# Two attention stages, softmax cross attention and routed experts over one activation

A Trainium2 kernel in raw Bass, and a series of changes to it. Each change is traced through the code, then its result is given.

Four stages update the activation `X` in SBUF: attention with a context `C`, gated attention, softmax attention against keys split into bf16 parts, and a top-4 mixture of 64 experts with overflow tiles and a shared hidden layer. Each stage opens its own stack of SBUF and PSUM tensors and releases it at its end, while `X`, `C`, `ident` and `half` stay allocated throughout. Inside a stage every engine has its own instruction queue, and counting semaphores order producers and consumers, with two-slot buffers indexed by `b % 2`, `n % 2` or `m % 2`. `link` makes the vector or pool queue wait for its own last instruction. DMAs add 16 per transfer, and `sources_left` waits at the start of `stage_c` for transfers still reading `stage_b` buffers.

## The inputs

The reference program's inputs, by name, type and shape:

~~~text
x: float32 [8, 128, 256]
ctx_2048: float32 [8, 128, 256]
L0_xattn_theta_w: float32 [64, 128]
L0_xattn_theta_b: float32 [64]
L0_xattn_phi_w: float32 [64, 128]
L0_xattn_phi_b: float32 [64]
L0_xattn_g_w: float32 [64, 128]
L0_xattn_g_b: float32 [64]
L0_xattn_ln_gamma: float32 [64, 256]
L0_xattn_ln_beta: float32 [64, 256]
L0_xattn_out_w: float32 [128, 64]
L0_xattn_out_b: float32 [128]
L0_ffn_conv_w: float32 [256, 2]
L0_ffn_Wq: float32 [256, 128]
L0_ffn_Wk: float32 [256, 128]
L0_ffn_Wv: float32 [256, 256]
L0_ffn_Wg: float32 [256, 256]
L0_ffn_router_w: float32 [16, 16, 2]
L0_ffn_Wout: float32 [256, 256]
L1_xattn_gamma: float32 []
L1_ffn_router_w: float32 [256, 64]
L1_ffn_router_bias: float32 [64]
L1_ffn_wg: float32 [64, 256, 64]
L1_ffn_wu: float32 [64, 256, 64]
L1_ffn_wd: float32 [64, 64, 256]
L1_ffn_swg: float32 [2, 256, 256]
L1_ffn_swu: float32 [2, 256, 256]
L1_ffn_swd: float32 [2, 256, 256]
~~~

## The kernel

This version passes the check below. Parts that the changes do not touch are left out, as marked.

~~~python
import numpy as np
import concourse.bass as bass
from concourse import mybir
from contextlib import ExitStack
F32 = mybir.dt.float32
BF16 = mybir.dt.bfloat16
ALU = mybir.AluOpType
ACT = mybir.ActivationFunctionType
X_AXIS = mybir.AxisListType.X
P = 128
NB = 8
T = 256
EPS = 1e-5
QPART = (0, 1, 2, 0, 1, 0)
KPART = (0, 0, 0, 1, 1, 2)
N_EXPERT = 64
OVER_TILES = 32
N_TILES = N_EXPERT + OVER_TILES
class Shared:
    pass
def stage_a(nc, shared, x, ctx_in, theta_wT, phi_wT, g_wT, out_wT2, col_consts, gamma2, beta2):
    stack = ExitStack()
    with stack:
        def sb(name, shape, dt=F32):
            return stack.enter_context(nc.sbuf_tensor(name, shape, dt))
        sem = shared.sem
        NP = NB // 2
# ... lines 28 to 61 left out
        PS = [stack.enter_context(nc.psum_tensor(f"ps{i}", [P, 512], F32)) for i in range(8)]
# ... lines 63 to 96 left out
        def _(sp):
            sp.dma_start(X[:, 0:2, :], x[0:2].rearrange("b p t -> p b t")).then_inc(sx, 16)
            sp.dma_start(X[:, 2:NB, :], x[2:NB].rearrange("b p t -> p b t")).then_inc(sx, 16)
            sp.wait_ge(s_ks, 3 * NP)
            for h in range(8):
                sp.dma_start(shared.kd[:, :, :, h, :].rearrange("d j b t -> d (j b) t"), ksp[16 * h:16 * h + 16, :, :, :].rearrange("p j b t -> p (j b) t")).then_inc(shared.s_kd, 16)
        @block.gpsimd
        def _(pool):
            pool.memset(ident[:, :], 0.0).then_inc(s_id, 1)
            pool.memset(blk64[:, :], 0.0).then_inc(s_id, 1)
            pool.memset(half[:, :], -0.5).then_inc(s_id, 1)
            pool.wait_ge(s_id, 3)
            pool.affine_select(out=ident[:, :], in_=ident[:, :], compare_op=ALU.not_equal, fill=1.0, base=0,
                               pattern=[[-1, P]], channel_multiplier=1).then_inc(s_id, 1)
            pool.wait_ge(s_id, 4)
            pool.memset(blk64[0:64, 0:64], 1.0 / 64).then_inc(s_id, 1)
            pool.wait_ge(s_id, 5)
            pool.memset(blk64[64:128, 64:128], 1.0 / 64).then_inc(s_id, 1)
            pool.wait_ge(s_id, 6)
            pool.wait_ge(s_mv, 1)
            pool.tensor_tensor(rstd[:, :], vare[:, :], half[:, 0:NB], ALU.pow).then_inc(s_rstd, 1)
            for i in range(NP):
                bs = slice(2 * i, 2 * i + 2)
                pool.wait_ge(sc_, 16)
                pool.tensor_copy(ksp[:, 0, bs, :], C[:, bs, :]).then_inc(s_ks, 1)
                pool.wait_ge(s_ks, 3 * i + 1)
                pool.tensor_tensor(kr[:, :, :], C[:, bs, :], ksp[:, 0, bs, :], ALU.subtract).then_inc(s_kr, 1)
                pool.wait_ge(s_kr, i + 1)
                pool.tensor_copy(ksp[:, 1, bs, :], kr[:, :, :]).then_inc(s_ks, 1)
                pool.wait_ge(s_ks, 3 * i + 2)
                pool.tensor_tensor(ksp[:, 2, bs, :], kr[:, :, :], ksp[:, 1, bs, :], ALU.subtract).then_inc(s_ks, 1)
                pool.wait_ge(s_ks, 3 * i + 3)
                pool.wait_ge(s_tv, i + 1)
                pool.tensor_tensor(trs[:, :], tm[:, 3:4], half[:, 0:1], ALU.pow).then_inc(s_tr, 1)
                pool.wait_ge(s_h1, i + 1)
                pool.tensor_tensor(h2[:, :], h1[:, :], gamma[:, :], ALU.mult).then_inc(s_h2, 1)
                pool.wait_ge(s_h2, i + 1)
                pool.tensor_tensor(h3[:, :], h2[:, :], beta[:, :], ALU.add).then_inc(s_h3, 1)
                pool.wait_ge(s_xa, i + 1)
                pool.wait_ge(sc_, 16)
                pool.tensor_tensor(X[:, 2 * i:2 * i + 2, :], xa[:, :, :], C[:, 2 * i:2 * i + 2, :], ALU.add).then_inc(s_x1, 1)
        @block.scalar
        def _(act):
# ... lines 140 to 173 left out
        def _(dve):
            n = [0]
            def link(ins):
                n[0] += 1
                ins.then_inc(s_dv, 1)
                dve.wait_ge(s_dv, n[0])
# ... lines 180 to 185 left out
            link(last)
            nc.vector.tensor_scalar(vare[:, :], mv[:, :, 1], EPS, None, ALU.add).then_inc(s_mv, 1)
            dve.wait_ge(s_rstd, 1)
            def xnorm(i):
# ... lines 190 to 216 left out
            def back(i):
# ... lines 218 to 223 left out
                link(nc.vector.tensor_tensor(tm[:, 0:1], tmv[:, 0:1], tmv[:, 0:1], ALU.mult))
                nc.vector.tensor_tensor(te[:, 1:2], tm[:, 0:1], tmv[:, 1:2], ALU.add).then_inc(s_te, 1)
                dve.wait_ge(s_st, i + 1)
                link(nc.vector.tensor_copy(tm[:, 1:3], PS[6][:, T:T + 2]))
                link(nc.vector.tensor_tensor(tm[:, 0:1], tm[:, 1:2], tm[:, 1:2], ALU.mult))
                link(nc.vector.tensor_tensor(tm[:, 0:1], tm[:, 2:3], tm[:, 0:1], ALU.subtract))
                nc.vector.tensor_scalar(tm[:, 3:4], tm[:, 0:1], EPS, None, ALU.add).then_inc(s_tv, 1)
                dve.wait_ge(s_tr, i + 1)
                if i:
# ... lines 233 to 237 left out
                nc.vector.scalar_tensor_tensor(xa[:, :, :], PS[7][:, :].rearrange("p (b t) -> p b t", b=2), outb,
                                               X[:, 2 * i:2 * i + 2, :], ALU.add, ALU.add).then_inc(s_xa, 1)
            xnorm(0)
            for i in range(NP + 1):
# ... lines 242 to 311 left out
def stage_b(nc, shared, conv_cols, w_qg, w_kv, rw, rot, w_out):
    stack = ExitStack()
    with stack:
        def sb(name, shape, dt=F32):
            return stack.enter_context(nc.sbuf_tensor(name, shape, dt))
        sem = shared.sem
        X, ident, half = shared.X, shared.ident, shared.half
        L, H, DK, DV = NB, 16, 8, 16
        NG = L // 2
# ... lines 321 to 339 left out
        XT = sb("b_XT", [P, 2, L + 1, P])
# ... lines 341 to 343 left out
        Q = sb("b_Q", [P, L, P])
        G = sb("b_G", [P, L, T])
        D = sb("b_D", [P, L, H])
        KV = sb("b_KV", [P, L, 384])
# ... lines 348 to 351 left out
        QR = sb("b_QR", [P, L, P])
        KR = sb("b_KR", [P, L, P])
# ... lines 354 to 363 left out
        AC = sb("b_AC", [P, L, L, H])
        prod = sb("b_prod", [P, 2, L * P])
        S = sb("b_S", [P, 2, L * H])
        S2 = sb("b_S2", [P, 2, L * H])
        W = sb("b_W", [P, 2, L * T])
        O = sb("b_O", [P, L, T])
# ... lines 370 to 376 left out
        PS = [stack.enter_context(nc.psum_tensor(f"b_ps{i}", [P, 512], F32)) for i in range(8)]
# ... lines 378 to 392 left out
        def _(sp):
            sp.dma_start(cw[:, :, :], conv_cols).then_inc(s_cw, 16)
            sp.dma_start(wa[:, :, 0:384], w_qg.rearrange("(c p) n -> p c n", p=P)).then_inc(s_w, 16)
            sp.dma_start(wb[:, :, :], w_kv.rearrange("(c p) n -> p c n", p=P)).then_inc(s_w, 16)
            sp.dma_start(rws[:, :, :, :], rw.partition_broadcast(P)).then_inc(s_rw, 16)
            sp.dma_start(trig[:, :, :, :], rot.partition_broadcast(P)).then_inc(s_tg, 16)
            sp.dma_start(wo[:, :, :], w_out.rearrange("(c p) n -> p c n", p=P)).then_inc(s_wo, 16)
            sp.wait_ge(shared.s_kd, 16 * 8)
            for j, part in enumerate(KPART):
                sp.dma_start(shared.KS[16 * j:16 * (j + 1), :, :, :], shared.kd[:, part, :, :, :]).then_inc(shared.s_kin, 16)
            sp.wait_ge(s_one3, 1)
            sp.dma_start(shared.KS[96:99, :, :, :].rearrange("j b h t -> j b (h t)"), one3[:, :].unsqueeze(1).broadcast_to([3, NB, 8 * T])).then_inc(shared.s_kin, 16)
            sp.wait_ge(s_z, 1)
            per = N_TILES // 6
            for j, rows in [(j, shared.XG) for j in range(6)] + [(4, shared.YD), (5, shared.YD)]:
                sp.dma_start(rows[P * per * j:P * per * (j + 1), :].rearrange("(p t) d -> p t d", p=P), zeros[:, :].unsqueeze(1).broadcast_to([P, per, T])).then_inc(shared.s_zeroed, 16)
        @block.gpsimd
        def _(pool):
            n = [0]
            def link(ins):
                n[0] += 1
                ins.then_inc(s_pl, 1)
                pool.wait_ge(s_pl, n[0])
# ... lines 416 to 424 left out
            pool.wait_ge(s_mv, 1)
            pool.tensor_tensor(rstd[:, :], vare[:, :], half[:, 0:L], ALU.pow).then_inc(s_rstd, 1)
            pool.wait_ge(s_tg, 16)
            def rot_k(g):
# ... lines 429 to 438 left out
                link(pool.tensor_tensor(t5[:, :, :, 1, :], k5[:, :, :, 0, :], sin, ALU.mult))
                pool.tensor_tensor(KR[:, ls, :], r1k[:, :, :], r2k[:, :, :], ALU.add).then_inc(s_kr, 1)
                pool.wait_ge(s_kr, g + 1)
            def prod_qk(l):
# ... lines 443 to 447 left out
            def gate(g):
                pool.wait_ge(s_ve, g + 1)
                pool.tensor_tensor(vr[:, :], ve[:, :], half[:, 0:4 * H], ALU.pow).then_inc(s_vr, 1)
                if g:
                    pool.wait_ge(s_on, g)
                pool.tensor_tensor(og[:, :, :], O[:, 4 * g:4 * g + 4, :], G[:, 4 * g:4 * g + 4, :], ALU.mult).then_inc(s_og, 1)
# ... lines 454 to 463 left out
        def _(act):
            for g in range(NG + 1):
                if g < NG:
                    act.wait_ge(s_t, g + 1)
                    for c in range(2):
                        last = nc.scalar.copy(XT[:, c, 1 + 2 * g:3 + 2 * g, :], PS[c][:, 0:256].rearrange("p (l b) -> p l b", l=2))
                    last.then_inc(s_xt, 1)
                    act.wait_ge(s_y, g + 1)
                    if g >= 2:
                        act.wait_ge(s_p, 2 * (g - 1))
                    nc.scalar.activation(xc[:, g % 2, :, :, :], y[:, :, :, :], ACT.Silu).then_inc(s_xc, 1)
                if g > 0:
                    for l in (2 * g - 2, 2 * g - 1):
                        act.wait_ge(s_p, l + 1)
                        bank = PS[2 + 2 * (l % 2)]
                        nc.scalar.activation(Q[:, l, :], bank[:, 0:P], ACT.Silu)
                        nc.scalar.activation(G[:, l, :], bank[:, P:P + T], ACT.Silu)
                        nc.scalar.copy(D[:, l, :], bank[:, 384:400]).then_inc(s_qgd, 1)
            act.wait_ge(s_abs, 1)
            nc.scalar.activation(sg[:, :, :], absd[:, :, :], ACT.Sigmoid).then_inc(s_sg, 1)
            for g in range(2):
                act.wait_ge(s_O, 4 * (g + 1))
                if g:
                    act.wait_ge(s_ve, g)
                nc.scalar.activation(sq[:, :, :], O[:, 4 * g:4 * g + 4, :], ACT.Square).then_inc(s_sq, 1)
                for j in range(4):
                    l = 4 * g + j
                    act.wait_ge(s_ot, l + 1)
                    if l >= 2:
                        act.wait_ge(s_y2, l - 1)
                    nc.scalar.copy(oT[:, l % 2, 0:T], PS[l % 2][:, 0:T]).then_inc(s_ots, 1)
        @block.vector
        def _(dve):
            n = [0]
            def link(ins):
                n[0] += 1
                ins.then_inc(s_dv, 1)
                dve.wait_ge(s_dv, n[0])
# ... lines 502 to 506 left out
            link(last)
            nc.vector.tensor_scalar(vare[:, :], mv[:, :, 1], EPS, None, ALU.add).then_inc(s_mv, 1)
            dve.wait_ge(s_rw, 16)
            link(nc.vector.tensor_tensor(rwd[:, :, :], rws[:, :, :, 1], rws[:, :, :, 0], ALU.subtract))
# ... lines 511 to 540 left out
            def take_kv(l):
                dve.wait_ge(s_p, l + 1)
                nc.vector.tensor_copy(KV[:, l, :], PS[3 + 2 * (l % 2)][:, 0:384]).then_inc(s_kv, 1)
# ... lines 544 to 554 left out
            for g in range(2):
# ... lines 556 to 565 left out
                link(nc.vector.tensor_tensor(t5[:, :, :, 1, :], q5[:, :, :, 0, :], sin, ALU.mult))
                nc.vector.tensor_tensor(QR[:, ls, :], r1[:, :, :], r2[:, :, :], ALU.add).then_inc(s_qr, 1)
                dve.wait_ge(s_qr, g + 1)
            nc.vector.scalar_tensor_tensor(absd[:, :, :], D[:, :, :], -1.0, D[:, :, :], ALU.mult, ALU.max).then_inc(s_abs, 1)
# ... lines 570 to 595 left out
            def head_norm(g):
# ... lines 597 to 599 left out
                link(nc.vector.reduce_sum(vs[:, :], sq[:, :, :].rearrange("p l (h d) -> p (l h) d", h=H), X_AXIS))
                nc.vector.tensor_scalar(ve[:, :], vs[:, :], 1.0 / DV, EPS, ALU.mult, ALU.add).then_inc(s_ve, 1)
            def scale(g):
                dve.wait_ge(s_vr, g + 1)
                dve.wait_ge(s_og, g + 1)
                nc.vector.tensor_tensor(on[:, g, :, :].rearrange("p l (h d) -> p (l h) d", h=H), og[:, :, :].rearrange("p l (h d) -> p (l h) d", h=H),
                                        vr[:, :].unsqueeze(2).broadcast_to([P, 4 * H, DV]), ALU.mult).then_inc(s_on, 1)
            def residual(l):
                dve.wait_ge(s_y2, l + 1)
                nc.vector.tensor_tensor(X[:, l, :], PS[2 + l % 2][:, 0:T], X[:, l, :], ALU.add).then_inc(s_x2, 1)
            for l in range(4):
                attend(l)
# ... lines 612 to 666 left out
def stage_c(nc, shared, gamma):
    stack = ExitStack()
    with stack:
        def sb(name, shape, dt=F32):
            return stack.enter_context(nc.sbuf_tensor(name, shape, dt))
        sem = shared.sem
        X, C, ident, half = shared.X, shared.C, shared.ident, shared.half
        H, D = 8, 16
        NC = T // P
        ROWS = 6 * D
        GROUPS = ((0, 2), (2, NB))
        gam = sb("c_gamma", [P, 1])
        stats = sb("c_stats", [P, NB, 6])
        mv = sb("c_mv", [P, NB, 2])
        vare = sb("c_vare", [P, NB])
        rstd = sb("c_rstd", [P, NB])
        KS = shared.KS
        VZ = sb("c_VZ", [P, NB, NC, 2, 4, 32])
        OZ = sb("c_OZ", [P, 2, 32])
        xn = sb("c_xn", [P, NB, T])
        qr = sb("c_qr", [P, NB, T])
        qsp = [sb(f"c_qsp{g}", [P, 3, hi - lo, T], BF16) for g, (lo, hi) in enumerate(GROUPS)]
        QS = sb("c_QS", [P, NB, H, T], BF16)
        nm = sb("c_nm", [P, 2, H, NC])
        nmr = sb("c_nmr", [16, P])
        nmT = sb("c_nmT", [16, P])
        nms = sb("c_nms", [16, 2, 3, P], BF16)
        pT = sb("c_pT", [P, 2, NC, H, T])
        pvz = sb("c_pvz_sb", [P, 2, 2 * T])
        rinv = sb("c_rinv", [P, T])
        ret = sb("c_ret", [P, 2, T])
        md = nc.dram_tensor("max_parts", (NB, 16, 3, P), BF16, kind="Internal").ap()
        qd = [nc.dram_tensor(f"q_parts{g}", (D, 3, hi - lo, H, T), BF16, kind="Internal").ap() for g, (lo, hi) in enumerate(GROUPS)]
        PM = [stack.enter_context(nc.psum_tensor(f"c_pm{i}", [P, 512], F32)) for i in range(2)]
        PE2 = [stack.enter_context(nc.psum_tensor(f"c_pe{i}", [P, 1024], F32)) for i in range(2)]
        PVZ = stack.enter_context(nc.psum_tensor("c_pvz", [P, 512], F32))
        PT = stack.enter_context(nc.psum_tensor("c_pt", [P, 512], F32))
        PV, PZ = PVZ[:, 0:T], PVZ[:, T:2 * T]
        s_gam, s_one = sem("c_gamma_in"), sem("c_ones")
        s_mv, s_rstd, s_q = sem("c_mv"), sem("c_rstd"), sem("c_q_split")
        s_qd = [sem(f"c_q_stored{j}") for j in range(2)]
        s_qin = [sem(f"c_q_loaded{j}") for j in range(2)]
        s_vt, s_vz = sem("c_v_transposed"), sem("c_v_sb")
        s_m1, s_mx, s_mt, s_ms = sem("c_scores"), sem("c_max"), sem("c_maxT"), sem("c_max_split")
        s_md, s_mtc, s_min = sem("c_max_stored"), sem("c_maxT_sb"), sem("c_max_loaded")
        s_s2, s_ex, s_pv, s_pvc, s_ret, s_x3 = sem("c_scoresT"), sem("c_exp"), sem("c_pv_done"), sem("c_pvz_copied"), sem("c_ret"), sem("c_x3")
        s_dv, s_pl = sem("c_dve_chain"), sem("c_pool_chain")
        def parts_of_q(eng, g):
            lo, hi = GROUPS[g]
            eng.wait_ge(s_q, g + 1)
            for h in range(H):
                eng.dma_start(qd[g][:, :, :, h, :].rearrange("d j b t -> d (j b) t"), qsp[g][D * h:D * (h + 1), :, :, :].rearrange("p j b t -> p (j b) t")).then_inc(s_qd[g], 16)
            eng.wait_ge(s_qd[g], 16 * H)
            for j, part in enumerate(QPART):
                eng.dma_start(QS[D * j:D * (j + 1), lo:hi, :, :], qd[g][:, part, :, :, :]).then_inc(s_qin[g], 16)
        def sources_left(eng):
            eng.wait_ge(shared.s_kin, 16 * 7)
            eng.wait_ge(shared.s_zeroed, 16 * shared.n_zero_dmas)
        block = stack.enter_context(nc.Block())
        @block.sync
        def _(sp):
            parts_of_q(sp, 0)
            for b in range(NB):
                sp.wait_ge(s_ms, b + 1)
                sp.dma_start(md[b], nms[:, b % 2, :, :]).then_inc(s_md, 16)
                sp.wait_ge(s_md, 16 * (b + 1))
                sp.dma_start(QS[ROWS:ROWS + 3, b, :, :].rearrange("j h (c q) -> j (h c) q", c=NC), md[b].rearrange("r j q -> j r q")).then_inc(s_min, 16)
                sp.wait_ge(s_min, 16 * (b + 1))
        @block.gpsimd
        def _(pool):
            n = [0]
            def link(ins):
                n[0] += 1
                ins.then_inc(s_pl, 1)
                pool.wait_ge(s_pl, n[0])
            sources_left(pool)
            pool.dma_start(gam[:, :], gamma.partition_broadcast(P)).then_inc(s_gam, 16)
            link(pool.memset(OZ[:, :, :], 0.0))
            link(pool.memset(OZ[:, 0, 0:D], 1.0))
            pool.memset(OZ[:, 1, D:2 * D], 1.0).then_inc(s_one, 1)
            pool.wait_ge(s_mv, 1)
            pool.tensor_tensor(rstd[:, :], vare[:, :], half[:, 0:NB], ALU.pow).then_inc(s_rstd, 1)
            pool.memset(VZ[:, :, :, :, :, :], 0.0).then_inc(s_one, 1)
            for b in range(NB):
                pool.wait_ge(s_ret, b + 1)
                pool.tensor_tensor(X[:, b, :], ret[:, b % 2, :], X[:, b, :], ALU.add).then_inc(s_x3, 1)
        @block.scalar
        def _(act):
            parts_of_q(act, 1)
            def take_values(b):
                act.wait_ge(s_pv, b + 1)
                if b >= 2:
                    act.wait_ge(s_ret, b - 1)
                nc.scalar.copy(pvz[:, b % 2, :], PVZ[:, :]).then_inc(s_pvc, 1)
            for b in range(NB):
                for u in range(4):
                    act.wait_ge(s_s2, 4 * b + u + 1)
                    if b >= 2 and u == 0:
                        act.wait_ge(s_pv, b - 1)
                    nc.scalar.activation(pT[:, b % 2, u // 2, 4 * (u % 2):4 * (u % 2) + 4, :], PE2[u % 2][:, :].rearrange("p (h q) -> p h q", h=4),
                                         ACT.Exp, scale=D ** -0.5).then_inc(s_ex, 1)
                if b:
                    take_values(b - 1)
            take_values(NB - 1)
        @block.vector
        def _(dve):
            n = [0]
            def link(ins):
                n[0] += 1
                ins.then_inc(s_dv, 1)
                dve.wait_ge(s_dv, n[0])
            sources_left(dve)
            for b in range(NB):
                last = nc.vector.bn_stats(stats[:, b, :], X[:, b, :])
            link(last)
            for b in range(NB):
                last = nc.vector.bn_aggr(mv[:, b, :], stats[:, b, :])
            link(last)
            nc.vector.tensor_scalar(vare[:, :], mv[:, :, 1], EPS, None, ALU.add).then_inc(s_mv, 1)
            dve.wait_ge(s_rstd, 1)
            for g, (lo, hi) in enumerate(GROUPS):
                for b in range(lo, hi):
                    last = nc.vector.tensor_scalar(xn[:, b, :], X[:, b, :], mv[:, b, 0:1], rstd[:, b:b + 1], ALU.subtract, ALU.mult)
                link(last)
# ... lines 791 to 799 left out
            def split_max(b):
                dve.wait_ge(s_mt, b + 1)
                if b >= 2:
                    dve.wait_ge(s_md, 16 * (b - 1))
                nc.vector.tensor_copy(nmT[:, :], PT[0:16, 0:P]).then_inc(s_mtc, 1)
                dve.wait_ge(s_mtc, b + 1)
                link(nc.vector.tensor_copy(nms[:, b % 2, 0, :], nmT[:, :]))
                link(nc.vector.tensor_tensor(nmr[:, :], nmT[:, :], nms[:, b % 2, 0, :], ALU.subtract))
                link(nc.vector.tensor_copy(nms[:, b % 2, 1, :], nmr[:, :]))
                nc.vector.tensor_tensor(nms[:, b % 2, 2, :], nmr[:, :], nms[:, b % 2, 1, :], ALU.subtract).then_inc(s_ms, 1)
                dve.wait_ge(s_ms, b + 1)
            def finish(b):
                dve.wait_ge(s_pvc, b + 1)
                link(nc.vector.reciprocal(rinv[:, :], pvz[:, b % 2, T:2 * T]))
                if b >= 2:
                    dve.wait_ge(s_x3, b - 1)
                nc.vector.scalar_tensor_tensor(ret[:, b % 2, :], pvz[:, b % 2, 0:T], gam[:, :], rinv[:, :], ALU.mult, ALU.mult).then_inc(s_ret, 1)
                dve.wait_ge(s_ret, b + 1)
            dve.wait_ge(s_one, 2)
            for b in range(NB):
                dve.wait_ge(s_vt, b + 1)
                for a in range(2):
                    last = nc.vector.tensor_copy(VZ[:, b, :, a, :, D * a:D * (a + 1)],
                                                 PM[b % 2][:, 0:T].rearrange("p (c i n) -> p c i n", c=NC, i=4)[:, :, :, D * a:D * (a + 1)])
                last.then_inc(s_vz, 1)
            for h in range(H):
                maxima(0, h)
            split_max(0)
            for h in range(H):
                maxima(1, h)
            dve.wait_ge(s_gam, 16)
# ... lines 831 to 844 left out
        def _(pe):
# ... lines 846 to 876 left out
            def values(b, u):
                c, a = u // 2, u % 2
                if u == 0:
                    pe.wait_ge(s_ex, 4 * (b + 1))
                    if b:
                        pe.wait_ge(s_pvc, b)
                for out_, w in ((PV, VZ[:, b, c, a, :, :]), (PZ, None)):
                    for i in range(4):
# ... lines 885 to 904 left out
def stage_d(nc, shared, w_router, router_bias, w_gate, w_up, w_down, out):
    stack = ExitStack()
    with stack:
        def sb(name, shape, dt=F32):
            return stack.enter_context(nc.sbuf_tensor(name, shape, dt))
        sem = shared.sem
        X, ident, half, XG = shared.X, shared.ident, shared.half, shared.XG
        E, F, K = N_EXPERT, 64, 4
        I32, U32 = mybir.dt.int32, mybir.dt.uint32
        FW = w_gate.shape[1]
        NG = E // 4
        NOG = OVER_TILES // 4
        NSH = (FW - E * F) // P
        NPAIR = NB * K
        WG = sb("d_WG", [P, 2, FW])
        WU = sb("d_WU", [P, 2, FW])
        WD = sb("d_WD", [P, FW // P, T])
        wr = sb("d_wr", [P, 2, E])
        bias = sb("d_bias", [P, E])
        iota = sb("d_iota", [P, E])
        iotai = sb("d_iotai", [P, E], I32)
        base_a = sb("d_base_a", [P, E])
        base_ba = sb("d_base_ba", [P, E])
        steps = sb("d_steps", [P, 7])
        tiles_row = sb("d_tiles_row", [1, OVER_TILES])
# ... lines 930 to 936 left out
        XN = sb("d_XN", [P, NB, T])
        XT = sb("d_XT", [P, 2, NB, P])
# ... lines 939 to 941 left out
        topi = sb("d_topi", [P, NB, 8], U32)
        topf = sb("d_topf", [P, NB, 8])
        oh = sb("d_oh", [P, NB, K, E], BF16)
        mask = sb("d_mask", [P, NB, E], BF16)
        nmx = sb("d_nmx", [P, NB])
        cnt = sb("d_cnt", [P, E])
        cmp7 = sb("d_cmp7", [P, 7, E])
        over = sb("d_over", [P, E])
        pref = sb("d_pref", [P, E])
        expf = sb("d_expf", [P, E])
        dba = sb("d_dba", [P, E])
        slot = sb("d_slot", [P, NB, E])
        scr = sb("d_scr", [P, NB, K, E])
        slotk = sb("d_slotk", [P, NPAIR])
        slots = sb("d_slots", [P, NPAIR], U32)
        wk = sb("d_wk", [P, NB, K])
        den = sb("d_den", [P, NB])
        rden = sb("d_rden", [P, NB])
        wt = sb("d_wt", [P, NB, K])
        eid = sb("d_eid", [1, OVER_TILES + 1])
        eidi = sb("d_eidi", [1, OVER_TILES + 1], I32)
        sgs = sb("d_sgs", [P, 2, 512])
        hs = sb("d_hs", [P, NSH, 512])
        xg = sb("d_xg", [P, 3, 4, T])
        xgT = sb("d_xgT", [P, 2, 2, 4, P])
# ... lines 967 to 969 left out
        ysb = XT[:, :, :, :].rearrange("p c (t u) n -> p c t (u n)", u=2)
        xgo = hs[:, 0:2, :].rearrange("p a (b t) -> p (a b) t", t=T)
        yso = hs[:, 2:4, :].rearrange("p a (b t) -> p (a b) t", t=T)
        wgo = sgs[:, 0, :].rearrange("p (c t f) -> p c t f", c=2, f=F)
        wuo = sgs[:, 1, :].rearrange("p (c t f) -> p c t f", c=2, f=F)
        YD = shared.YD
        PS = [stack.enter_context(nc.psum_tensor(f"d_ps{i}", [P, 512], F32)) for i in range(8)]
        PGATE, PUP, PY, PX = PS[0:2], PS[2:4], PS[4:6], PS[6:8]
        def sems(*names):
            return [sem("d_" + n) for n in names]
        s_w, s_wd, s_const, s_mv, s_rstd, s_xn = sems("w_in", "wd_in", "consts", "mv", "rstd", "xn")
        s_t, s_xt, s_r, s_mask, s_rank, s_slot = sems("xT_done", "xT_sb", "router", "mask", "rank", "slots")
        s_lgm, s_ex, s_wt, s_eid, s_sc = sems("lg_minus_max", "exp", "weights", "overflow_experts", "scattered")
        s_sgu, s_ssg, s_sh, s_sy, s_shx = sems("sh_gate_up", "sh_silu", "sh_hidden", "sh_down", "sh_added")
        s_xg = sems("xg_in0", "xg_in1", "xg_in2")
        s_xo, s_px, s_xea, s_xed, s_gu = sems("overflow_in", "xg_transposed", "xgT_act", "xgT_dve", "gate_up")
# ... lines 986 to 996 left out
        def _(sp):
            sp.dma_start(wr[:, :, :], w_router.rearrange("(c p) n -> p c n", p=P)).then_inc(s_w, 16)
            sp.dma_start(bias[:, :], router_bias.partition_broadcast(P)).then_inc(s_w, 16)
            sp.dma_start(WD[:, E * F // P:, :], w_down[E * F:, :].rearrange("(c p) n -> p c n", p=P)).then_inc(s_w, 16)
            for q in range(4):
                n = E * F // P // 4
                sp.dma_start(WD[:, n * q:n * (q + 1), :], w_down[P * n * q:P * n * (q + 1), :].rearrange("(c p) n -> p c n", p=P)).then_inc(s_wd, 16)
            sp.wait_ge(s_sc, 16 * NPAIR)
            for g in range(NG):
                if g >= 3:
                    sp.wait_ge(s_px, g - 2)
                sp.dma_start(xg[:, g % 3, :, :], XG[512 * g:512 * (g + 1), :].rearrange("(t p) d -> p t d", p=P)).then_inc(s_xg[g % 3], 16)
            sp.wait_ge(s_eid, 1)
            def load_overflow(i, results_left=None):
                sp.dma_start(xgo[:, :, :], XG[bass.ds(ROW0 + i * 512, 512), :].rearrange("(t p) d -> p t d", p=P)).then_inc(s_xo, 16)
                for j in range(4):
                    e = sp.value_load(eidi[0:1, bass.ds(i * 4 + j, 1)], min_val=0, max_val=E - 1)
                    sp.dma_start(wgo[:, :, j, :], wg_v[:, :, bass.ds(e * F, F)]).then_inc(s_xo, 16)
                    if j == 3 and results_left is not None:
                        sp.wait_ge(s_yso, results_left)
                    sp.dma_start(wuo[:, :, j, :], wu_v[:, :, bass.ds(e * F, F)]).then_inc(s_xo, 16)
                    sp.dma_start(wdo[64 * (j % 2):64 * (j % 2) + 64, j // 2, :], w_down[bass.ds(e * F, F), :]).then_inc(s_xo, 16)
            load_overflow(0)
            n_over = sp.value_load(eidi[0:1, OVER_TILES:OVER_TILES + 1], min_val=0, max_val=OVER_TILES - 1)
            with sp.Fori(1, NOG) as i:
                with sp.If(i * 4 < n_over):
                    sp.wait_ge(s_py, i + NG)
                    load_overflow(i, i * 16)
            for b in range(NB):
                sp.wait_ge(s_x4, b + 1)
                sp.dma_start(out[b], X[:, b, :]).then_inc(s_out, 16)
            sp.wait_ge(s_out, 16 * NB)
        @block.gpsimd
        def _(pool):
            n = [0]
            def link(ins):
                n[0] += 1
                ins.then_inc(s_pl, 1)
                pool.wait_ge(s_pl, n[0])
# ... lines 1036 to 1045 left out
            pool.wait_ge(s_mv, 1)
            pool.tensor_tensor(rstd[:, :], vare[:, :], half[:, 0:NB], ALU.pow).then_inc(s_rstd, 1)
            pool.wait_ge(shared.s_zeroed, 16 * shared.n_zero_dmas)
            pool.wait_ge(s_xn, NB)
# ... lines 1050 to 1077 left out
        def _(act):
# ... lines 1079 to 1084 left out
            for b in range(NB):
                act.wait_ge(s_t, b + 1)
                nc.scalar.copy(XT[:, :, b, :], (PX[0] if b % 2 == 0 else PY[1])[:, 0:T].rearrange("p (c t) -> p c t", c=2)).then_inc(s_xt, 1)
            act.wait_ge(s_lgm, 1)
            nc.scalar.activation(lb[:, :, :], lb[:, :, :], ACT.Exp).then_inc(s_ex, 1)
            for n in range(2 * NSH):
                act.wait_ge(s_sgu, n + 1)
                if n >= 2:
                    act.wait_ge(s_sh, n - 1)
                nc.scalar.activation(sgs[:, n % 2, :], PGATE[n % 2][:, :], ACT.Silu).then_inc(s_ssg, 1)
            for g in range(NG + 1):
                if g < NG:
# ... lines 1097 to 1105 left out
                if g:
                    m = g - 1
                    act.wait_ge(s_py, m + 1)
                    if m >= 2:
                        act.wait_ge(s_yst[m % 2], 16 * (m // 2))
                    nc.scalar.copy(ysb[:, m % 2, 0:4:2, :], PY[0][:, :].rearrange("p (t n) -> p t n", t=2)).then_inc(s_ya, 1)
            act.wait_ge(s_eid, 1)
            n_over = act.value_load(eidi[0:1, OVER_TILES:OVER_TILES + 1], min_val=0, max_val=OVER_TILES - 1)
            with act.Fori(0, NOG) as i:
                with act.If(i * 4 < n_over):
# ... lines 1116 to 1119 left out
                    act.wait_ge(s_py, i + (NG + 1))
                    nc.scalar.copy(yso[:, 0:4:2, :], PY[0][:, :].rearrange("p (t n) -> p t n", t=2)).then_inc(s_ya, 1)
        @block.vector
        def _(dve):
            n = [0]
            def link(ins):
                n[0] += 1
                ins.then_inc(s_dv, 1)
                dve.wait_ge(s_dv, n[0])
            for b in range(NB):
                last = nc.vector.bn_stats(stats[:, b, :], X[:, b, :])
            link(last)
            for b in range(NB):
                last = nc.vector.bn_aggr(mv[:, b, :], stats[:, b, :])
            link(last)
            nc.vector.tensor_scalar(vare[:, :], mv[:, :, 1], EPS, None, ALU.add).then_inc(s_mv, 1)
            dve.wait_ge(s_rstd, 1)
            for b in range(NB):
                nc.vector.tensor_scalar(XN[:, b, :], X[:, b, :], mv[:, b, 0:1], rstd[:, b:b + 1], ALU.subtract, ALU.mult).then_inc(s_xn, 1)
            dve.wait_ge(s_w, 48)
            dve.wait_ge(s_r, 1)
            link(nc.vector.tensor_copy(lg[:, :, :], PX[1][:, :].rearrange("p (b e) -> p b e", b=NB)))
            link(nc.vector.tensor_tensor(lb[:, :, :], lg[:, :, :], bias[:, :].unsqueeze(1).broadcast_to([P, NB, E]), ALU.add))
            for b in range(NB):
                last = nc.vector.max(top[:, b, :], lb[:, b, :])
            link(last)
            for b in range(NB):
                last = nc.vector.max_index(topi[:, b, :], top[:, b, :], lb[:, b, :])
            link(last)
            link(nc.vector.tensor_copy(topf[:, :, :], topi[:, :, :]))
            dve.wait_ge(s_const, 1)
            link(nc.vector.tensor_tensor(oh[:, :, :, :], iota[:, :].unsqueeze(1).unsqueeze(1).broadcast_to([P, NB, K, E]),
# ... lines 1152 to 1154 left out
            link(nc.vector.tensor_reduce(nmx[:, :], lg[:, :, :], X_AXIS, ALU.max, negate=True))
            nc.vector.tensor_tensor(lb[:, :, :], lg[:, :, :], nmx[:, :].unsqueeze(2).broadcast_to([P, NB, E]), ALU.add).then_inc(s_lgm, 1)
            dve.wait_ge(s_rank, 1)
            link(nc.vector.tensor_copy(cnt[:, :], PX[0][:, 0:E]))
            link(nc.vector.tensor_tensor(cmp7[:, :, :], cnt[:, :].unsqueeze(1).broadcast_to([P, 7, E]), steps[:, :].unsqueeze(2).broadcast_to([P, 7, E]), ALU.is_gt))
            link(nc.vector.reduce_sum(over[:, :], cmp7[:, :, :].rearrange("p j e -> p e j"), X_AXIS))
            link(nc.vector.tensor_tensor_scan(pref[:, :], over[:, :], zero_row[:, :], 0.0, ALU.add, ALU.add))
            link(nc.vector.tensor_tensor(expf[:, :], pref[:, :], over[:, :], ALU.subtract))
            link(nc.vector.scalar_tensor_tensor(dba[:, :], expf[:, :], float(P), base_ba[:, :], ALU.mult, ALU.add))
            ge = scr[:, 0:2, :, :].rearrange("p a b e -> p (a b) e")
            t1 = scr[:, 2:4, :, :].rearrange("p a b e -> p (a b) e")
            t2 = scr[:, 4:6, :, :].rearrange("p a b e -> p (a b) e")
            rank = PX[1][:, :].rearrange("p (b e) -> p b e", b=NB)
            nc.vector.tensor_tensor(t2, rank, base_a[:, :].unsqueeze(1).broadcast_to([P, NB, E]), ALU.add)
            link(nc.vector.tensor_scalar(ge, rank, float(P), None, ALU.is_ge))
            link(nc.vector.tensor_tensor(t1, ge, dba[:, :].unsqueeze(1).broadcast_to([P, NB, E]), ALU.mult))
            link(nc.vector.tensor_tensor(slot[:, :, :], t1, t2, ALU.add))
            for q in range(2):
                bs = slice(4 * q, 4 * q + 4)
                link(nc.vector.tensor_tensor(scr[:, bs, :, :], oh[:, bs, :, :], slot[:, bs, :].unsqueeze(2).broadcast_to([P, 4, K, E]), ALU.mult))
                link(nc.vector.reduce_sum(slotk[:, 16 * q:16 * q + 16], scr[:, bs, :, :].rearrange("p b k e -> p (b k) e"), X_AXIS))
                nc.vector.tensor_copy(slots[:, 16 * q:16 * q + 16], slotk[:, 16 * q:16 * q + 16]).then_inc(s_slot, 1)
            ecmp = scr[0:1, :, :, :].rearrange("p b k e -> p (b k) e")
            dve.wait_ge(s_slot, 2)
            link(nc.vector.tensor_tensor(ecmp, pref[0:1, :].unsqueeze(1).broadcast_to([1, OVER_TILES, E]), tiles_row[:, :].unsqueeze(2).broadcast_to([1, OVER_TILES, E]), ALU.is_le))
            link(nc.vector.reduce_sum(eid[:, 0:OVER_TILES], ecmp, X_AXIS))
            link(nc.vector.tensor_scalar(eid[:, 0:OVER_TILES], eid[:, 0:OVER_TILES], float(E - 1), None, ALU.min))
            link(nc.vector.tensor_copy(eid[:, OVER_TILES:OVER_TILES + 1], pref[0:1, E - 1:E]))
            nc.vector.tensor_copy(eidi[:, :], eid[:, :]).then_inc(s_eid, 1)
            def shared_hidden(n):
                dve.wait_ge(s_ssg, n + 1)
                if n == NSH:
                    dve.wait_ge(s_sy, 2)
                nc.vector.tensor_tensor(hs[:, n % NSH, :], PUP[n % 2][:, :], sgs[:, n % 2, :], ALU.mult).then_inc(s_sh, 1)
            def shared_add(m):
                dve.wait_ge(s_sy, m + 1)
                nc.vector.tensor_tensor(X[:, 2 * m:2 * m + 2, :], PY[m % 2][:, :].rearrange("p (b t) -> p b t", b=2), X[:, 2 * m:2 * m + 2, :], ALU.add).then_inc(s_shx, 1)
            for n_ in range(NSH):
                shared_hidden(n_)
            dve.wait_ge(s_ex, 1)
            dve.wait_ge(s_eid, 1)
            link(nc.vector.tensor_tensor(scr[:, :, :, :], oh[:, :, :, :], lb[:, :, :].unsqueeze(2).broadcast_to([P, NB, K, E]), ALU.mult))
            link(nc.vector.reduce_sum(wk[:, :, :].rearrange("p b k -> p (b k)"), scr[:, :, :, :].rearrange("p b k e -> p (b k) e"), X_AXIS))
            link(nc.vector.reduce_sum(den[:, :], wk[:, :, :], X_AXIS))
            link(nc.vector.reciprocal(rden[:, :], den[:, :]))
            nc.vector.tensor_tensor(wt[:, :, :], wk[:, :, :], rden[:, :].unsqueeze(2).broadcast_to([P, NB, K]), ALU.mult).then_inc(s_wt, 1)
            shared_add(0)
            shared_add(1)
            for n_ in range(NSH, 2 * NSH):
                shared_hidden(n_)
            shared_add(2)
            shared_add(3)
            for g in range(NG + 1):
                if g < NG:
# ... lines 1209 to 1212 left out
                if g < NG:
                    dve.wait_ge(s_sg, g + 1)
                    if g >= 2:
                        dve.wait_ge(s_py, g - 1)
                    nc.vector.tensor_tensor(h[:, g % 2, :], PUP[g % 2][:, 0:2 * P], sg[:, g % 2, :], ALU.mult).then_inc(s_h, 1)
                if g:
                    m = g - 1
                    dve.wait_ge(s_py, m + 1)
                    if m >= 2:
                        dve.wait_ge(s_yst[m % 2], 16 * (m // 2))
                    nc.vector.tensor_copy(ysb[:, m % 2, 1:4:2, :], PY[1][:, :].rearrange("p (t n) -> p t n", t=2)).then_inc(s_yd, 1)
            n_over = dve.value_load(eidi[0:1, OVER_TILES:OVER_TILES + 1], min_val=0, max_val=OVER_TILES - 1)
            with dve.Fori(0, NOG) as i:
                with dve.If(i * 4 < n_over):
                    dve.wait_ge(s_px, i + (NG + 1))
                    nc.vector.tensor_copy(xgT[:, 0, 1, :, :], PX[1][:, :].rearrange("p (t n) -> p t n", t=4)).then_inc(s_xed, 1)
                    dve.wait_ge(s_sg, i + (NG + 1))
                    nc.vector.tensor_tensor(h[:, 0, :], PUP[0][:, 0:2 * P], sg[:, 0, :], ALU.mult).then_inc(s_h, 1)
                    dve.wait_ge(s_py, i + (NG + 1))
                    nc.vector.tensor_copy(yso[:, 1:4:2, :], PY[1][:, :].rearrange("p (t n) -> p t n", t=2)).then_inc(s_yd, 1)
            for b in range(NB):
                dve.wait_ge(s_yg[b % 2], 16 * K * (b // 2 + 1))
                for k in range(K):
                    ins = nc.vector.scalar_tensor_tensor(X[:, b, :], xg[:, b % 2, k, :], wt[:, b, k:k + 1], X[:, b, :], ALU.mult, ALU.add)
                    if k < K - 1:
                        link(ins)
                ins.then_inc(s_x4, 1)
        @block.tensor
        def _(pe):
            for b in range(NB):
                pe.wait_ge(s_xn, b + 1)
                if b >= 2:
                    pe.wait_ge(s_xt, b - 1)
                bank = PX[0] if b % 2 == 0 else PY[1]
                for c in range(2):
                    last = nc.tensor.transpose(bank[:, c * P:(c + 1) * P], XN[:, b, c * P:(c + 1) * P], ident[:, :])
# ... lines 1249 to 1259 left out
            def shared_gate_up(n):
                tg, fc = n // NSH, n % NSH
                if n >= 2:
                    pe.wait_ge(s_sh, n - 1)
                for bank, w in ((PGATE, WG), (PUP, WU)):
                    for c in range(2):
# ... lines 1266 to 1268 left out
            def shared_down(m):
                pe.wait_ge(s_sh, NSH * (m // 2 + 1))
                if m >= 2:
                    pe.wait_ge(s_shx, m - 1)
                for j in range(2):
                    b = 2 * m + j
                    for fc in range(NSH):
                        last = nc.tensor.matmul(PY[m % 2][:, j * T:(j + 1) * T], hs[:, fc, (b % 4) * P:(b % 4 + 1) * P], WD[:, E * F // P + fc, :],
                                                start=(fc == 0), stop=(fc == NSH - 1))
                last.then_inc(s_sy, 1)
            pe.wait_ge(s_wsh, 32)
            shared_gate_up(0)
# ... lines 1281 to 1321 left out
            pe.wait_ge(s_wgu, 16 * 8)
            pe.wait_ge(s_shx, 4)
            pe.wait_ge(s_sh, 2 * NSH)
            for g in range(NG):
                pe.wait_ge(s_xea, g + 1)
# ... lines 1327 to 1355 left out
def build(nc, x, ctx_in, theta_wT, phi_wT, g_wT, out_wT2, col_consts, gamma2, beta2,
# ... lines 1357 to 1359 left out
    with stack:
        shared = Shared()
        shared.sem = lambda name: stack.enter_context(nc.semaphore(name))
        shared.X = stack.enter_context(nc.sbuf_tensor("X", [P, NB, T], F32))
        shared.C = stack.enter_context(nc.sbuf_tensor("C", [P, NB, T], F32))
        shared.ident = stack.enter_context(nc.sbuf_tensor("ident", [P, P], F32))
        shared.half = stack.enter_context(nc.sbuf_tensor("half", [P, 64], F32))
        shared.YD = nc.dram_tensor("expert_rows_out", (N_TILES * P, T), F32, kind="Internal").ap()
        shared.XG = nc.dram_tensor("expert_rows_in", (N_TILES * P, T), F32, kind="Internal").ap()
        shared.kd = nc.dram_tensor("k_parts", (16, 3, NB, 8, T), BF16, kind="Internal").ap()
        shared.s_zeroed = shared.sem("expert_rows_zeroed")
        shared.s_kd, shared.s_kin = shared.sem("k_stored"), shared.sem("k_loaded")
        with nc.sbuf_tensor("KS", [P, NB, 8, T], BF16) as shared.KS:
            with nc.sbuf_tensor("ksp", [P, 3, NB, T], BF16) as shared.ksp:
# ... lines 1374 to 1377 left out
def kernel(**inputs):
# ... lines 1379 to 1383 left out
    def own_half(w):
        z = np.zeros_like(w)
        return np.stack([np.concatenate([w, z]), np.concatenate([z, w])], axis=1)
# ... lines 1387 to 1393 left out
    def side_by_side(routed, common):
        return np.concatenate([w.transpose(1, 0, 2).reshape(T, -1) for w in (routed, common)], axis=1)
# ... lines 1396 to 1411 left out
    for name, v in host.items():
        v = np.ascontiguousarray(v)
        arrays[name + "_dram"] = v
        args.append(nc.dram_tensor(name + "_dram", v.shape, _mybir.dt.from_np(v.dtype), kind="ExternalInput").ap())
    args.append(nc.dram_tensor("out_dram", (NB, P, T), F32, kind="ExternalOutput").ap())
# ... lines 1417 to 1420 left out
~~~

## The check

Each version is built for the chip and then run in the instruction-level simulator with its race detector on. The run must end, and the outputs must be finite and agree with the reference within bounds. A version can fail by a data race (a PSUM bank conflict among them), a semaphore race, a deadlock, NaN or inf, wrong values, a read of memory that it has not written, or a refusal by the build. The simulator fills memory that was never written with NaN and refuses most reads of bytes that still belong to an earlier tile.

## Change 1, to the kernel above

~~~diff
--- before.py
+++ after.py
@@ -693,6 +693,7 @@
         nms = sb("c_nms", [16, 2, 3, P], BF16)
         pT = sb("c_pT", [P, 2, NC, H, T])
         pvz = sb("c_pvz_sb", [P, 2, 2 * T])
+        minus1 = sb("c_minus1", [P, T])
         rinv = sb("c_rinv", [P, T])
         ret = sb("c_ret", [P, 2, T])
         md = nc.dram_tensor("max_parts", (NB, 16, 3, P), BF16, kind="Internal").ap()
@@ -741,6 +742,7 @@
                 pool.wait_ge(s_pl, n[0])
             sources_left(pool)
             pool.dma_start(gam[:, :], gamma.partition_broadcast(P)).then_inc(s_gam, 16)
+            link(pool.memset(minus1[:, :], -1.0))
             link(pool.memset(OZ[:, :, :], 0.0))
             link(pool.memset(OZ[:, 0, 0:D], 1.0))
             pool.memset(OZ[:, 1, D:2 * D], 1.0).then_inc(s_one, 1)
@@ -748,8 +750,12 @@
             pool.tensor_tensor(rstd[:, :], vare[:, :], half[:, 0:NB], ALU.pow).then_inc(s_rstd, 1)
             pool.memset(VZ[:, :, :, :, :, :], 0.0).then_inc(s_one, 1)
             for b in range(NB):
+                pool.wait_ge(s_pvc, b + 1)
+                if b >= 2:
+                    pool.wait_ge(s_x3, b - 1)
+                link(pool.tensor_tensor(rinv[:, :], pvz[:, b % 2, T:2 * T], minus1[:, :], ALU.pow))
+                pool.tensor_tensor(ret[:, b % 2, :], pvz[:, b % 2, 0:T], rinv[:, :], ALU.mult).then_inc(s_ret, 1)
                 pool.wait_ge(s_ret, b + 1)
-                pool.tensor_tensor(X[:, b, :], ret[:, b % 2, :], X[:, b, :], ALU.add).then_inc(s_x3, 1)
         @block.scalar
         def _(act):
             parts_of_q(act, 1)
@@ -809,12 +815,8 @@
                 nc.vector.tensor_tensor(nms[:, b % 2, 2, :], nmr[:, :], nms[:, b % 2, 1, :], ALU.subtract).then_inc(s_ms, 1)
                 dve.wait_ge(s_ms, b + 1)
             def finish(b):
-                dve.wait_ge(s_pvc, b + 1)
-                link(nc.vector.reciprocal(rinv[:, :], pvz[:, b % 2, T:2 * T]))
-                if b >= 2:
-                    dve.wait_ge(s_x3, b - 1)
-                nc.vector.scalar_tensor_tensor(ret[:, b % 2, :], pvz[:, b % 2, 0:T], gam[:, :], rinv[:, :], ALU.mult, ALU.mult).then_inc(s_ret, 1)
                 dve.wait_ge(s_ret, b + 1)
+                nc.vector.scalar_tensor_tensor(X[:, b, :], ret[:, b % 2, :], gam[:, :], X[:, b, :], ALU.mult, ALU.add).then_inc(s_x3, 1)
             dve.wait_ge(s_one, 2)
             for b in range(NB):
                 dve.wait_ge(s_vt, b + 1)
~~~

The change moves the reciprocal, now a power of `minus1`, and its product to the pool, and gives `finish` the multiplication by `gam` and the addition into `X`. Two things are to be checked: whether `s_x3` and `s_ret` release each slot of `ret` and `pvz` only after its last read, and whether `minus1` and `gam` are complete before their first reads.

In block b the pool passes `pool.wait_ge(s_pvc, b + 1)`, so ACT's copy into `pvz[:, b % 2, :]`, an SBUF tensor, is complete. The slot's last read is the product that raises `s_ret` to b + 1. ACT refills the slot in block b + 2, where its wait on `s_ret` asks for b + 1. The pool rewrites `ret[:, b % 2, :]` in block b + 2 once `s_x3` is b + 1, after `finish(b)` has read it. `rinv` stays on the pool, held by `link` and `pool.wait_ge(s_ret, b + 1)`. `finish(b)` needs pool block b, which needs, besides the copy that `finish(b)` itself awaited before, only `finish(b - 2)`, so no circle closes.

The memset covers all of `minus1`, follows `sources_left(pool)`, and is link 1; the first `ALU.pow` into `rinv` is link 4. In the printed lines `gam` is read only in `finish`. `dve.wait_ge(s_gam, 16)` stands before any `finish` call, behind the `VZ` copies, `maxima` and `split_max(0)`. The Trainium skill's page "DMA: Bandwidth & Descriptors" states that the full 16 means all data has landed.

Verdict: it passes the check.

Result: the version passed the check.

## Change 2, to the kernel above

~~~diff
--- before.py
+++ after.py
@@ -914,6 +914,8 @@
         FW = w_gate.shape[1]
         NG = E // 4
         NOG = OVER_TILES // 4
+        AHEAD = 2
+        NS = NG + AHEAD
         NSH = (FW - E * F) // P
         NPAIR = NB * K
         WG = sb("d_WG", [P, 2, FW])
@@ -951,7 +953,7 @@
         expf = sb("d_expf", [P, E])
         dba = sb("d_dba", [P, E])
         slot = sb("d_slot", [P, NB, E])
-        scr = sb("d_scr", [P, NB, K, E])
+        scr = shared.C[:, :, :].rearrange("p b (k e) -> p b k e", k=K)
         slotk = sb("d_slotk", [P, NPAIR])
         slots = sb("d_slots", [P, NPAIR], U32)
         wk = sb("d_wk", [P, NB, K])
~~~

The change makes `scr` in `stage_d` a rearranged view of `shared.C` instead of a tensor of its own, and defines the constants `AHEAD` and `NS`. Two things are to be checked: whether every read of `shared.C` as context data has finished before the first write through `scr`, and whether the view gives each slice and rearrange of `scr` the shape and elements it needs.

The first printed write through `scr` is `nc.vector.tensor_tensor(t2, rank, ...`, behind the vector queue's waits on `s_rstd`, `s_r` and `s_rank`. The pool's reads of `C` in `stage_a` lie ahead of the `rstd` power that raises `s_rstd`. `s_r` and `s_rank` guard the tensor engine's results in `PX`, and its `stage_c` work lies ahead of those. Its `stage_d` transposes also waited on `s_xt` from ACT, which places ACT's earlier work before them. The Trainium skill's page "PSUM — Partial Sum Buffer" states that the ScalarE, VectorE and GpSimdE queues are strict FIFO and that matmuls complete in program order. `stage_d` takes `X`, `ident`, `half` and `XG` from `shared`, never `C` as context, so every context read is over.

`shared.C` is `[P, 8, 256]` in F32. Splitting 256 into `k=K`, 4, gives e = 64 = `E`, so the view is `[P, 8, 4, 64]` with strides 256, 64 and 1, exactly a dense tensor's. `scr[:, 0:2, :, :]` still folds to 8 rows, and `ecmp` to 32, which is `OVER_TILES`. `AHEAD` and `NS` only add two numbers.

Verdict: it passes the check.

Result: the version passed the check.

## Change 3, on top of change 1

~~~diff
--- before.py
+++ after.py
@@ -742,7 +742,6 @@
                 pool.wait_ge(s_pl, n[0])
             sources_left(pool)
             pool.dma_start(gam[:, :], gamma.partition_broadcast(P)).then_inc(s_gam, 16)
-            link(pool.memset(minus1[:, :], -1.0))
             link(pool.memset(OZ[:, :, :], 0.0))
             link(pool.memset(OZ[:, 0, 0:D], 1.0))
             pool.memset(OZ[:, 1, D:2 * D], 1.0).then_inc(s_one, 1)
~~~

The change removes the pool's linked memset of `minus1` to -1.0 and leaves the tensor and the `ALU.pow` that reads it in place. Two things are to be checked: whether the pool's `link` count and `s_pl` agree at every later wait, and whether every element of `minus1` holds -1.0 when the `ALU.pow` into `rinv` reads it.

`link` adds one to `n[0]`, increments `s_pl` by one and waits for that number, all as the calls are made. With the memset gone the two linked `OZ` memsets are 1 and 2, and the eight `ALU.pow` calls into `rinv` are 3 to 10. Increments and waits still agree, and `s_one` still reaches the 2 that the vector queue asks for.

`minus1 = sb("c_minus1", [P, T])` only reserves 1024 bytes in each partition. In the version it starts from, the removed memset was the line that wrote them; the one use left is the `ALU.pow`, which takes `minus1[:, :]` as its exponent.

For b = 0 the pool passes `pool.wait_ge(s_pvc, b + 1)` and that `ALU.pow` reads all 128 × 256 elements. `stage_c` opens its stack after `stage_b` has released its own, so these bytes either still belong to an earlier tensor or were never written, and the check refuses both. On a chip the leftover bits would become the exponents, and `rinv`, `ret` and `X` would be wrong.

Verdict: it reads memory that it has not written, or goes out of bounds.

Result: the version read memory that it had not written, or went out of bounds.

~~~text
RuntimeError: Attempt to read data for sbuf tensor c_minus1 (id: 116) accessed memory that's potentially conflicting with
  - b_S2 (line 316, 
~~~
